# A change to a kernel

A Trainium2 kernel in raw Bass. Each change is traced through the code before it is run; then its result is given, and at the end why.

## The inputs

From the reference program:

~~~python
kernel_name = 'mk_adaln_ffn_d1_seqx_r2_74cfd7'
~~~

The reference program's inputs, by name, type and shape:

~~~text
x: float32 [16, 512, 512]
itok_B_0_6: int32 [16]
L0_cond_down_w: float32 [8, 512, 128]
L0_cond_down_b: float32 [8, 128]
L0_cond_up_w: float32 [8, 128, 512]
L0_cond_up_b: float32 [8, 512]
L0_cond_ln_g: float32 [8, 512]
L0_cond_ln_b: float32 [8, 512]
L0_ffn_w_gate: float32 [1536, 512]
L0_ffn_w_up: float32 [1536, 512]
L0_ffn_w_down: float32 [512, 1536]
~~~

## The kernel

This version passes the check below. Parts that the changes do not touch are left out, as marked.

~~~python
import concourse.bass as bass
from concourse import mybir
from contextlib import ExitStack
F32, F16, BF16 = mybir.dt.float32, mybir.dt.float16, mybir.dt.bfloat16
I16, U16, I32, U32 = mybir.dt.int16, mybir.dt.uint16, mybir.dt.int32, mybir.dt.uint32
ALU = mybir.AluOpType
ACT = mybir.ActivationFunctionType
AX = mybir.AxisListType
P = 128
B, S, H = 16, 512, 512
KB = 128
I = 1536
HK = H // P
ST = S // P
TILE = HK * S
NB = 4
CH = NB * S
CPB = I // P // NB
NCH = B * CPB
SL = 1536
NSL = 4
NG = 3
GP = I // NG
BLK = 32
NS = I * H // BLK // P
# ... lines 26 to 33 left out
NSG = B // 2 * NG
HS = SL // 2
# ... lines 36 to 42 stand in the diff
def adaln_ffn(nc, x, xT, ids, wd_dn, wu_dn, upb, cols, wnat, wtr, out):
    s_scr = nc.dram_tensor("s_scr", (2, P, NS), F32).ap()
    r_scr = nc.dram_tensor("r_scr", (2, P, NS), F32).ap()
    gate_scr = nc.dram_tensor("gate_scr", (NCH, P, CH), F32).ap()
# ... lines 47 to 53 stand in the diff
        def sem(name):
            return ctx.enter_context(nc.semaphore(name))
# ... lines 56 to 58 left out
        AEND = A0 + 46080
        hmem = sb("hmem", [P, AEND // 4], F32)
# ... lines 61 to 80 left out
        def carve(mem, at, cols_, dt):
            size = 2 if dt in (F16, I16, U16, BF16) else 4
            v = mem[:, at // 4:(at + cols_ * size) // 4]
            return v if dt == F32 else v.bitcast(dt)
# ... lines 85 to 87 left out
        R2, R3, R4 = range(2), range(3), range(4)
# ... lines 89 to 94 left out
        wu_hi, wu_lo = [carve(hmem, 65536 + n * 24576, NSL * SL, F16).rearrange("p (a b) -> p a b", b=SL)
                        for n in range(2)]
        assert A0 == slot(B)
# ... lines 98 to 111 stand in the diff
        def by_kt(v, kt):
# ... lines 113 to 167 left out
        def o_both(n):
            return o_mem[n % 9].rearrange("p (v m) -> p v m", v=2)
        def t_both(p, c):
# ... lines 171 to 181 stand in the diff
        halves = [slice(q * CH // 2, (q + 1) * CH // 2) for q in range(2)]
        pz, py, ptr = 0, [1, 2, 3], 4
        part_ps = psum[:, ptr:ptr + 4, :].rearrange("p (q a) n -> p q a n", q=2)
        part_ps = [part_ps[:, :, 0, :], part_ps[:, :, 1, 0:3 * P]]
# ... lines 186 to 192 stand in the diff
        ids_in = sem("ids_in")
# ... lines 194 to 199 left out
        prep_in, prep_q, filler_ok = pair("prep_in"), sem("prep_q"), sem("filler_ok")
        part_f16, part_tr, part_hi_ok, part_evac = sem("part_f16"), sem("part_tr"), sem("part_hi_ok"), sem("part_evac")
        prep_w, prep_hi, prep_lo = sem("prep_w"), sem("prep_hi"), sem("prep_lo")
# ... lines 203 to 211 left out
        p_done = {n: sem("p_done%d" % n) for n in range(1, 8)}
        c1_ok, u2_ok, u4_ok = sem("c1_ok"), sem("u2_ok"), sem("u4_ok")
        c11_ok, c12_ok, c21_ok, c22_ok = sem("c11_ok"), sem("c12_ok"), sem("c21_ok"), sem("c22_ok")
        g_abs, g_stored, wdn_out, wdn_in = sem("g_abs"), pair("g_stored"), sem("wdn_out"), sem("wdn_in")
# ... lines 216 to 218 left out
        hi2_ok, split2_ok = sem("hi2_ok"), sem("split2_ok")
# ... lines 220 to 226 left out
        e_in, e_pin = [sem("e_in%d" % n) for n in range(3)], pair("e_pin")
# ... lines 228 to 247 stand in the diff
        m_order = (1, 6, 2, 5, 7, 3, 4)
        m_first = (1, 2, 6, 5, 7, 3, 4)
        def m_count(i, k_):
            return 7 * i + (m_order if i else m_first).index(k_) + 1
        def mh_count(i, k_):
            return 7 * i - 2 + m_order.index(k_) + 1 if i else m_first.index(k_) - 1
# ... lines 254 to 266 stand in the diff
        def quadrant(i, kh, u):
            at = (2 * i + u) * TILE + kh * TILE // 2
            return hq[:, at:at + TILE // 2]
        def wait(engine, semaphore, value):
            if not (isinstance(value, int) and value <= 0):
                engine.wait_ge(semaphore, value)
# ... lines 273 to 279 left out
        def _(sp):
# ... lines 281 to 305 left out
            def load_y(b):
# ... lines 307 to 309 left out
                    sp.wait_ge(bias_out, 16)
# ... lines 311 to 336 stand in the diff
            load_col(0)
# ... lines 338 to 382 left out
            for n in range(NSG - 1):
# ... lines 384 to 388 left out
                if n in (6, 7):
# ... lines 390 to 406 stand in the diff
            for p in range(2):
# ... lines 408 to 412 left out
            sp.wait_ge(g_abs, 4 * (NSG - 1))
            load_gate(1, 1, gin_in)
# ... lines 415 to 423 stand in the diff
                for p in range(2):
# ... lines 425 to 434 left out
            def up_chunk(n, m, uses, last):
                store_raw(n, m, u_evac, up_scr, u_stored, uses)
                sp.wait_ge(gg_ok, n + 1)
# ... lines 438 to 457 stand in the diff
            sp.wait_ge(gg_ok, NCH)
            sp.dma_start(g_scr[NCH - 1], gg[1]).then_inc(gg_stored[1], 16)
            for q in range(2):
                sp.wait_ge(u_evac[1], NCH // 2 + q)
                sp.dma_start(up_scr[NCH - 1][:, halves[q]], raw[1][:, halves[q]]).then_inc(u_stored[1], 16)
# ... lines 463 to 481 left out
            def load_x(i, kind):
                q = 4 * i + kinds.index(kind)
                wait(sp, x_moved[q % XR], 32 * (q // XR))
                sp.dma_start(xr[q % XR], quadrant_of(xT, i, kind)).then_inc(x_moved[q % XR], 16)
            for n in range(2, NCH):
                sp.wait_ge(e_uq, n - 1)
                load_up(n)
                wait(sp, e_oq, n - 2)
                load_gate_product(n)
                i, r = n // 6, n % 6
                if n == 3:
                    load_x(0, "c11")
                    load_x(0, "c21")
                if n == 5:
# ... lines 496 to 507 stand in the diff
        @block.gpsimd
        def _(pool):
# ... lines 510 to 524 left out
            def part_values(p):
# ... lines 526 to 528 left out
                nc.gpsimd.tensor_tensor(tiles(nat[0][p]), tiles(part_16[p % 2]),
                                        scale.to_broadcast([P, NB, H // BLK, BLK]), ALU.mult).then_inc(prep_w, 1)
            def part_lower(p):
                pool.wait_ge(prep_hi, p + 1)
                for kt in range(2):
# ... lines 534 to 554 stand in the diff
                nc.gpsimd.tensor_tensor(rr[b % 2], ve[b % 2], nhalf, ALU.pow).then_inc(rstd_ok, 1)
            nc.gpsimd.memset(nhalf, -0.5).then_inc(const_ok, 1)
            pool.wait_ge(const_ok, 10)
            for b in range(B):
# ... lines 559 to 563 left out
                if b == 2:
# ... lines 565 to 585 stand in the diff
                pad(i, "c12")
        @block.scalar
        def _(act):
            def part_float(p):
                act.wait_ge(prep_q, p + 1)
                nc.scalar.activation(part_16[p % 2], part_q[p % 2], ACT.Copy).then_inc(part_f16, 1)
            def part_upper(p):
                act.wait_ge(prep_w, p + 1)
                for kt in range(2):
                    hi = part_half(p, kt, 0).rearrange("p (a c) -> p a c", c=P)
                    last = nc.scalar.activation(hi, by_kt(nat[0][p], kt), ACT.Copy)
                last.then_inc(prep_hi, 1)
            def evac_round(p, kt):
                act.wait_ge(part_tr, 2 * p + kt + 1)
# ... lines 600 to 612 stand in the diff
                wait(act, y_done, 4 * b - 4)
# ... lines 614 to 678 left out
            def upper_m(i, k_):
# ... lines 680 to 686 left out
                else:
                    n = {5: 1, 6: 2, 7: 3, 4: 4}[k_]
                    act.wait_ge(t_ok, t_count(i, n))
                    src = (t_next if i else t_first)[(n - 1) % 2]
                    nc.scalar.activation(m_hi[k_], src, ACT.Copy, scale=0.25).then_inc(mh_ok, 1)
            for n in range(NSG):
                i, part = n // NG, n % NG
# ... lines 694 to 701 stand in the diff
                    quant_h(3)
                elif part == 0:
# ... lines 704 to 723 left out
                if part == 2 and n < NSG - 1:
                    upper_m(i + 1, 2)
                    upper_m(i + 1, 5)
# ... lines 727 to 734 stand in the diff
            nc.scalar.activation(k("fsig"), k("qf"), ACT.Sigmoid).then_inc(fsig_ok, 1)
            act.wait_ge(flag_ok, 1)
            flag = act.value_load(flag_sb[0:1, 0:1], min_val=0, max_val=1)
            def gate_sigmoid(n, p, uses, arrived, qdone, u_free, g_free, sdone):
                act.wait_ge(arrived[p], 16 * uses + 16)
                wait(act, g_free, n)
# ... lines 741 to 755 left out
            def up_chunk(n, m, uses):
                gate_sigmoid(n, m % 2, uses, gin_in, gq_ok, su_ok, gg_ok, sig_ok)
                evac(n, m, uses, u_mm, u_red, u_stored, u_evac)
                act.wait_ge(u_evac[m % 2], uses + 1)
                wait(act, u_red[(m + 1) % 2], uses + m % 2)
                nc.scalar.activation(up_abs, raw[m % 2], ACT.Abs).then_inc(up_abs_ok, 1)
# ... lines 762 to 783 left out
            def quant_up(n):
                act.wait_ge(e_pin[n % 2], 16 * (n // 2) + 16)
                wait(act, e_split, n - 2)
                nc.scalar.activation(uq[n % 3], pin2[n % 2], ACT.Identity, scale=k("cu")).then_inc(e_uq, 1)
# ... lines 788 to 790 left out
            for q in range(2):
                act.wait_ge(top_in[q], 32)
                nc.scalar.activation(u_top[:, halves[q]], p_top[:, halves[q]], ACT.Abs, scale=k("cu")).then_inc(d_uq, 1)
# ... lines 794 to 796 left out
            with act.If(flag2 > 0):
                with act.Fori(0, NCH) as i:
# ... lines 799 to 874 stand in the diff
                if i + 2 < B // 2:
                    quant_up(n0 + 6)
            store_out(B // 2 - 1, "c12")
            for g in R2:
                act.wait_ge(d_out, NQ + g)
                act.dma_start(quadrant_of(out, B // 2 - 1, "c21")[:, g, :], xr[(NQ - 1) % XR][:, g, :]).then_inc(
                    x_moved[(NQ - 1) % XR], 16)
        @block.vector
        def _(dve):
            count = [0]
            def link(ins):
                count[0] += 1
                ins.then_inc(kstep, 1)
                dve.wait_ge(kstep, count[0])
# ... lines 889 to 903 left out
            def scales_second(group, m0, ms):
# ... lines 905 to 913 left out
                for m in range(ms):
                    last = V.tensor_scalar(sn[:, m * NS:(m + 1) * NS], sc[:, m * NS:(m + 1) * NS],
                                           k("F%d" % (m0 + m)), None, ALU.mult)
                last.then_inc(scales_ok, 1)
            def part_quant(p):
                scale = nat_r[0][:, p * 64:(p + 1) * 64].rearrange("p (i b) -> p i b", i=NB).unsqueeze(3)
                wait(dve, prep_w, p - 1)
# ... lines 921 to 936 stand in the diff
                hi, lo = [wgs[:, 2 * p + kt, n * 1792:(n + 1) * 1792].rearrange("p (q c) -> p q c", q=2) for n in range(2)]
                V.scalar_tensor_tensor(lo[:, :, 0:512], part_ps[0], 4.0, hi[:, :, 0:512], ALU.mult, ALU.subtract)
                V.scalar_tensor_tensor(lo[:, :, 512:896], part_ps[1], 1.0, hi[:, :, 512:896],
                                       ALU.mult, ALU.subtract).then_inc(part_evac, 1)
            V.memset(k("mg"), 1536.0)
            V.memset(k("mh"), -24576.0)
            V.memset(carve(hmem, 0, S, BF16), 0.0).then_inc(filler_ok, 1)
# ... lines 944 to 1089 left out
            for n in range(NSG):
# ... lines 1091 to 1105 left out
                else:
# ... lines 1107 to 1120 left out
                    if n == NSG - 1:
                        dve.wait_ge(p_done[6], 2 * NSG)
# ... lines 1123 to 1127 left out
                if n == 8:
# ... lines 1129 to 1139 stand in the diff
                elif part == 0:
                    lower_m(i, 4)
                if part == 2 and n < NSG - 1:
# ... lines 1143 to 1193 left out
            def up_chunk(n, m, uses):
                h = m % 2
                sig_u(n, sig_ok, su_ok)
                wait(dve, gg_stored[h], 16 * uses)
                V.scalar_tensor_tensor(gg[h], gq, k("cG"), su16, ALU.mult, ALU.mult).then_inc(gg_ok, 1)
                dve.wait_ge(gg_ok, n + 1)
                if isinstance(n, int):
                    dve.wait_ge(u_evac[h], uses + 1)
                else:
                    dve.wait_ge(up_abs_ok, n + 1)
                V.tensor_reduce(umax[:, bass.ds(n, 1)], raw[h], AX.X, ALU.max, apply_absolute_value=True)
                if isinstance(n, int):
                    dve.wait_ge(up_abs_ok, n + 1)
                V.tensor_tensor_reduce(up_abs, gg[h], up_abs, 1.0, 0.0, ALU.mult, ALU.max, gu_max[:, 0:1]).then_inc(u_red[h], 1)
                dve.wait_ge(u_red[h], uses + 1)
                V.tensor_scalar(rmax[:, bass.ds(n, 1)], gu_max[:, 0:1], 1.0, None, ALU.mult).then_inc(u_rmax, 1)
# ... lines 1210 to 1246 left out
            link(V.tensor_tensor(k("sfu"), k("sf"), k("su"), ALU.mult))
            link(V.tensor_scalar(k("nb"), k("rf"), NEG_BOUND, 0.5, ALU.mult, ALU.add))
            link(V.scalar_tensor_tensor(k("near"), rall[:, NCH:NCH + 1], k("nb"), top[:, 1:2], ALU.mult, ALU.max))
            link(V.tensor_scalar(k("gap"), k("near"), top[:, 0:1], k("cu"), ALU.subtract, ALU.mult))
            V.tensor_scalar(flag2_sb[:, :], k("gap"), MARGIN, None, ALU.is_ge).then_inc(flag2_ok, 1)
# ... lines 1252 to 1271 left out
            V.tensor_tensor(k("om"), omax[:, NCH:NCH + 1], omax[:, NCH + 1:NCH + 2], ALU.max).then_inc(om_ok, 1)
            dve.wait_ge(oma_ok, 1)
            link(V.tensor_tensor(k("om"), k("oma"), k("sfu"), ALU.mult))
# ... lines 1275 to 1281 stand in the diff
                V.scalar_tensor_tensor(uq[n % 3], gin2[n % 3], k("cO"), uq[n % 3], ALU.mult, ALU.mult).then_inc(e_oq, 1)
            def lower_o(n):
# ... lines 1284 to 1291 stand in the diff
                    at_end = v.stop == CH
                    quant = V.scalar_tensor_tensor(q, gin2[n % 3][:, v], k("cO"), q, ALU.mult, ALU.mult)
                    if at_end:
                        quant.then_inc(e_oq, 1)
# ... lines 1296 to 1309 stand in the diff
                b12, b22 = [o_both(6 * i + 3 + c)[:, :, v] for v in halves]
                dst, a, b, op = {1: (other, b12, b11, ALU.subtract), 2: (chain, chain, b11, ALU.add),
# ... lines 1312 to 1319 stand in the diff
                    dve.wait_ge(d_t, dt_count(i, 3, c))
                    dve.wait_ge(p_done[7], used(i, c))
                if n == 4:
                    dve.wait_ge(d_t, dt_count(i, 2, c))
                    dve.wait_ge(p_done[6], used(i, c))
                V.tensor_tensor(dst, a, b, op).then_inc(d_t, 1)
# ... lines 1326 to 1377 stand in the diff
                combine_o(i, 2, 0)
                if more:
                    lower_o(n0)
# ... lines 1381 to 1402 left out
        def _(pe):
# ... lines 1404 to 1504 left out
            def product(n, k_):
# ... lines 1506 to 1510 left out
                for g in range(2):
# ... lines 1512 to 1526 left out
                    for kt in range(2):
# ... lines 1528 to 1533 left out
                        last = T.matmul(bank[:, g, :], lo, mh, start=False, stop=(kt == 1), skip_group_check=chained)
                    last.then_inc(p_done[k_], 1)
            for n in range(NSG):
                for k_ in (1, 2, 6, 5, 7, 3) if n == 0 else (1, 4, 6, 2, 5, 7, 3):
                    product(n - 1 if k_ == 4 else n, k_)
# ... lines 1539 to 1560 stand in the diff
                    src = t_both(1 - i % 2 if k_ == 5 else i % 2, c)
                bank = {1: x_bank, 6: x_bank, 5: x_bank, 7: y_bank, 4: y_bank, 2: z_bank, 3: w_bank}[k_]
# ... lines 1563 to 1577 stand in the diff
                        mh, ml = [src[:, part, j * S:(j + 1) * S] for part in R2]
                        first, end = c == 0 and j == 0 and not chained, c == CPB - 1 and j == 1
                        T.matmul(bank[:, g, :], hi, mh, start=first, stop=False, skip_group_check=chained)
                        T.matmul(bank[:, g, :], hi, ml, start=False, stop=False, skip_group_check=chained)
                        last = T.matmul(bank[:, g, :], lo, mh, start=False, stop=end, skip_group_check=chained)
                    if g == 1 or c == CPB - 1:
                        last.then_inc(p_done[k_], 1)
# ... lines 1585 to 1601 stand in the diff
                whole_product(i, 3)
            whole_product(B // 2 - 1, 4)
# ... lines 1604 to 1645 left out
~~~

## The check

Each version is built for the chip and then run in the instruction-level simulator with its race detector on. The run must end, and the outputs must be finite and agree with the reference within bounds. A version can fail by a data race, a semaphore race, a deadlock, NaN or inf, wrong values, a read of memory that it has not written, or a refusal by the build. The simulator fills memory that was never written with NaN and refuses most reads of bytes that still belong to an earlier tile.

## Change 1, to the kernel above

~~~diff
--- before.py
+++ after.py
@@ -36,7 +36,7 @@
 NUH = 2 * NSL
 NU = 12
 UC = 4 * P
-MC = 7 * P
+MC = 8 * P
 NQ = 2 * B
 XR = 6
 MARGIN = -36000.0
@@ -47,7 +47,7 @@
     up_scr = nc.dram_tensor("up_scr", (NCH, P, CH), F32).ap()
     b_scr = nc.dram_tensor("b_scr", (upb.shape[0], PARTS, H), BF16).ap()
     g_scr = nc.dram_tensor("g_scr", (NCH, P, CH), I16).ap()
-    wdn_scr = nc.dram_tensor("wdn_scr", (NU, P, 2 * MC), F16).ap()
+    wdn_scr = nc.dram_tensor("wdn_scr", (P, NU * UC), F32).ap()
     with ExitStack() as ctx:
         def sb(name, shape, dt):
             return ctx.enter_context(nc.sbuf_tensor(name, shape, dt))
@@ -98,14 +98,11 @@
         prep_at, prep_i = (77824, 102400), (77824 + 9216, 77824 + 10752)
         prep = [[carve(hmem, prep_at[p] + n * 3072, HS, F32) for n in range(3)] + [carve(hmem, prep_i[p], HS, I16)]
                 for p in R2]
-        mats = [carve(hmem, prep_at[p], MC, F32) for p in R2]
-        unit_r, unit_s = [[carve(hmem, prep_at[p] + 3584 + n * 2048, UC, F32) for p in R2] for n in R2]
-        unit_q = [carve(hmem, prep_i[p], UC, I16) for p in R2]
-        unit_lo, unit_hi = [[carve(hmem, prep_at[p] + 3584 + n * 2048, MC, F16) for p in R2] for n in R2]
+        mats = carve(hmem, 128000, MC, F32)
         def blocks_of(v):
             return v.rearrange("p (a c) -> p a c", c=P)
-        def mat(p, n):
-            return mats[p][:, n * P:(n + 1) * P]
+        def mat(n):
+            return mats[:, n * P:(n + 1) * P]
         nat = [[carve(hmem, at + p * 8192, 2048, F32) for p in R3] for at in (slot(11), 65536)]
         part_16 = [carve(hmem, slot(15 - p), NB * H, F16) for p in R2]
         part_q = [w.bitcast(I16) for w in part_16]
@@ -171,11 +168,12 @@
             return carve(hmem, 65536 + p * 24576 + c * 4096, CH, F16).rearrange("p (v m) -> p v m", v=2)
         xr = [mem3(hmem, M0 + 16384 + n * 4096, 2, S) for n in range(XR)]
         carry = [mem3(wgf, 16384, 2, S), mem3(hmem, 114688, 2, S)]
-        wd_at = [77824 + 3584 * n for n in range(3)] + [102400 + 3584 * n for n in range(3)] + [3584 * n for n in range(6)]
-        wd_third = [carve(hmem, wd_at[n], m * 2 * MC, F16).rearrange("p (u c) -> p u c", u=m) for n, m in ((0, 3), (3, 3), (6, 6))]
-        wd_mat = {1: 4, 2: 2, 3: 6, 4: 0, 5: 1, 6: 3, 7: 5}
+        wd_at = [77824 + 4096 * n for n in range(3)] + [102400 + 4096 * n for n in range(3)] + [4096 * n for n in range(6)]
+        wd_unit = [carve(hmem, at, 2 * MC, F16) for at in wd_at]
+        wd_mat = {"A11": 4, "A12": 2, "A21": 6, "A22": 0, 1: 4, 2: 2, 3: 7, 4: 0, 5: 1, 6: 3, 7: 5}
         def wd(e, g, k_, part):
-            return carve(hmem, wd_at[2 * e + g] + part * 2 * MC + wd_mat[k_] * 2 * P, P, F16)
+            at = part * MC + wd_mat[k_] * P
+            return wd_unit[2 * e + g][:, at:at + P]
         psum = ctx.enter_context(nc.psum_tensor("psum", [P, 8, 512], F32))
         half = [psum[:, 4 * p:4 * p + 4, :] for p in range(2)]
         half1 = [h.rearrange("p a n -> p (a n)") for h in half]
@@ -186,7 +184,7 @@
         z_bank, w_bank, x_bank, y_bank = [psum[:, 2 * n:2 * n + 2, :] for n in range(4)]
         names = ("smax0 smax1 smax2 sall0 sall1 sall2 F0 F1 F2 Fi0 Fi1 Fi2 hm hma sh rh "
                  "gm gp gma gpa shg sg rg cq qf fsig fu fpos fm fma fsel sf rf cG sgn um uma shu su ru cu "
-                 "om oma sfu so ro cO cD gap nb near mg mh").split()
+                 "om oma sfu so ro cO cD cE gap nb near mg mh").split()
         def k(n, w=1):
             a = names.index(n)
             return K[:, a:a + w]
@@ -228,20 +226,13 @@
         e_uq, e_oq, e_hi, e_split, e_first = sem("e_uq"), sem("e_oq"), sem("e_hi"), sem("e_split"), sem("e_first")
         e_up, d_t, d_copy, d_add, d_out = sem("e_up"), sem("d_t"), sem("d_copy"), sem("d_add"), sem("d_out")
         x_moved = [sem("x_moved%d" % n) for n in range(XR)]
-        prep_s = sem("prep_s")
+        unit_s, unit_ok, e_mm = sem("unit_s"), sem("unit_ok"), sem("e_mm")
         quant_at = {4 + 2 * p: p for p in range(NG)}
         values_at = {5 + 2 * p: p for p in range(NG)}
         lower_at = {6 + 2 * p: p for p in range(NG)}
         round_at = {8 + r: (r // 2, r % 2) for r in range(2 * NG)}
         quant_dve, quant_act = (0, 2, 6, 14), (1, 3, 7, 15, 13, 5, 12, 4, 8, 9, 10, 11)
-        items_at = {12 + 3 * n + c: t for n in range(2) for c, t in enumerate(((4 * n,), (4 * n + 1, 4 * n + 2), (4 * n + 3,)))}
-        items_at[17] = (NUH - 1, NUH)
-        items_at.update({18 + n: (NUH + 2 * n + 1, NUH + 2 * n + 2) for n in range(5)})
-        items_at[NSG - 1] = (NUH + NU - 1,)
-        def early_items(n):
-            return items_at.get(n, ())[:1]
-        def late_items(n):
-            return items_at.get(n, ())[1:]
+        halves_at = {12 + 3 * n + c: h for n in range(4) for c, h in enumerate(((4 * n,), (4 * n + 1, 4 * n + 2), (4 * n + 3,)))}
         def half_slice(w, h):
             return w[:, h // 2, h % 2 * HS:(h % 2 + 1) * HS]
         maxima_at = {4: (0, 1), 5: (2,), 6: (3,), 7: (4, 5)}
@@ -254,13 +245,15 @@
         def t_count(i, n):
             return 4 * i + n
         def used(i, c):
-            return 2 * NSG + 4 * i + (1, 2, 4)[c]
+            return 2 * NSG + 4 * (i - 1) + (1, 2, 4)[c]
         def ready(i, g):
-            return 2 * NSG + 4 * i + 3 + g
+            return 2 * NSG + 4 * (i - 1) + 3 + g
         kinds = ("c11", "c22", "c12", "c21")
         pads = ("c11", "c21", "c22", "c12")
+        def out_count(i, kind):
+            return 4 * i + (kinds if i else pads).index(kind) + 1
         def dt_count(i, n, c):
-            return 12 * i + 3 * ((3, 1, 2, 4) if i else (3, 2, 1, 4)).index(n) + c + 1
+            return 12 * (i - 1) + 3 * (3, 1, 2, 4).index(n) + c + 1
         def quadrant_of(v, i, kind):
             h = {"1": 0, "2": 2 * P}[kind[1]]
             return v[2 * i + int(kind[2]) - 1, h:h + 2 * P, :].rearrange("(k p) t -> p k t", p=P)
@@ -311,26 +304,27 @@
                 sp.dma_start(bup[b % 2], b_scr[bass.ds(p, 1)].rearrange("a r n -> (a r) n")).then_inc(in_y[b % 2], 16)
             def load_x_in(b):
                 sp.dma_start(xin[b % 4], x[b].rearrange("(t p) h -> p t h", p=P)).then_inc(in_x[b % 4], 16)
-            def load_item(t):
-                p = t % 2
-                if t >= 2:
-                    sp.wait_ge(prep_lo, NG + t - 1)
-                if t >= NUH + 2:
-                    spill_unit(t - 2 - NUH)
-                    sp.wait_ge(wdn_out, 32 * (t - 1 - NUH))
-                if t < NUH:
-                    s, cs, (w, r, s_) = t // 2, slice(t % 2 * HS, (t % 2 + 1) * HS), prep[p][:3]
-                    sp.dma_start(w, wtr[s][:, cs]).then_inc(prep_in[p], 16)
-                else:
-                    s, cs, r, s_ = NSL + (t - NUH) // 3, slice((t - NUH) % 3 * UC, ((t - NUH) % 3 + 1) * UC), unit_r[p], unit_s[p]
-                    sp.dma_start(blocks_of(mats[p])[:, 0:7:2, :], blocks_of(wtr[s][:, cs])).then_inc(prep_in[p], 16)
-                for dst, rows in ((r, r_rows), (s_, s_rows)):
+            def load_half(h):
+                s, cs, p = h // 2, slice(h % 2 * HS, (h % 2 + 1) * HS), h % 2
+                if h >= 2 and h < NUH + 2:
+                    sp.wait_ge(prep_lo, NG + h - 1)
+                if h >= NUH + 2:
+                    spill_half(h - 2)
+                    sp.wait_ge(wdn_out, 16 * (h - 1 - NUH))
+                sp.dma_start(prep[p][0], wtr[s][:, cs]).then_inc(prep_in[p], 16)
+                for dst, rows in ((prep[p][1], r_rows), (prep[p][2], s_rows)):
                     for q in range(4):
                         sp.dma_start(dst[32 * q:32 * q + 32, :],
                                      rows[s, q, cs].partition_broadcast(BLK)).then_inc(prep_in[p], 16)
-            def spill_unit(d):
-                for n, src in enumerate((unit_hi[d % 2], unit_lo[d % 2])):
-                    sp.dma_start(wdn_scr[d][:, n * MC:(n + 1) * MC], src).then_inc(wdn_out, 16)
+            def spill_half(h):
+                sp.wait_ge(prep_w, NG + h + 1)
+                at = (h - NUH) * HS
+                sp.dma_start(wdn_scr[:, at:at + HS], prep[h % 2][0]).then_inc(wdn_out, 16)
+            def load_unit(d):
+                if d >= NU // 2:
+                    sp.wait_ge(split2_ok, 6)
+                wait(sp, unit_ok, d)
+                sp.dma_start(blocks_of(mats)[:, 0:7:2, :], blocks_of(wdn_scr[:, d * UC:(d + 1) * UC])).then_inc(wdn_in, 16)
             load_xT(0)
             sp.wait_ge(ids_in, 16)
             load_wd(0)
@@ -390,17 +384,14 @@
                     load_blocks(1, 2, ((0,), (1, 2))[n - 6])
                 if n == 11:
                     spill_scales()
-                    load_item(0)
-                    load_item(1)
-                for t in early_items(n - 1):
-                    load_item(t + 2)
+                    load_half(0)
+                    load_half(1)
+                for h in halves_at.get(n - 1, ()):
+                    load_half(h + 2)
                 if n > 0:
                     store_gate(n - 1, 0)
-                for t in late_items(n - 1):
-                    load_item(t + 2)
             store_gate(NSG - 2, 1)
-            for t in early_items(NSG - 2):
-                load_item(t + 2)
+            load_half(2 * NUH - 1)
             store_gate(NSG - 2, 0)
             for q in (2, 5):
                 sp.wait_ge(p_done[q], 2 * NSG)
@@ -415,9 +406,8 @@
             store_gate(NSG - 1, 1)
             store_gate(NSG - 1, 0)
             sp.wait_ge(g_stored[1], 16 * NCH // 2)
-            for d in (NU - 2, NU - 1):
-                sp.wait_ge(prep_lo, NG + NUH + d + 1)
-                spill_unit(d)
+            for h in (2 * NUH - 2, 2 * NUH - 1):
+                spill_half(h)
             sp.wait_ge(flag_ok, 1)
             flag = sp.value_load(flag_sb[0:1, 0:1], min_val=0, max_val=1)
             with sp.If(flag > 0):
@@ -438,20 +428,17 @@
                 if not last:
                     load_gate(n + 2, m % 2, gin_in)
                 sp.dma_start(g_scr[bass.ds(n, 1)].rearrange("a p n -> p (a n)"), gg[m % 2]).then_inc(gg_stored[m % 2], 16)
-            sp.wait_ge(wdn_out, 32 * NU)
-            for n in range(2):
-                sp.dma_start(wd_third[n], wdn_scr[3 * n:3 * n + 3].rearrange("u p c -> p u c")).then_inc(wdn_in, 16)
-            with sp.Fori(0, B // 2 - 1) as i:
-                for m in range(6):
-                    up_chunk(6 * i + m, m, 3 * i + m // 2, False)
+            sp.wait_ge(wdn_out, 16 * NUH)
+            for n in range(NCH - 1):
+                up_chunk(n, n % 2, n // 2, n == NCH - 2)
+                if n % 3 == 0 and n // 3 < NU:
+                    load_unit(n // 3)
             def load_up(n):
+                if n == 0:
+                    sp.wait_ge(unit_ok, NU)
                 sp.dma_start(pin2[n % 2], up_scr[n]).then_inc(e_pin[n % 2], 16)
             def load_gate_product(n):
                 sp.dma_start(gin2[n % 3], g_scr[n]).then_inc(e_in[n % 3], 16)
-            sp.wait_ge(split2_ok, 6)
-            sp.dma_start(wd_third[2], wdn_scr[6:NU].rearrange("u p c -> p u c")).then_inc(wdn_in, 16)
-            for m in range(5):
-                up_chunk(42 + m, m, 21 + m // 2, m >= 4)
             sp.wait_ge(gq_ok, NCH)
             load_gate_product(0)
             load_up(0)
@@ -496,12 +483,12 @@
                     load_x(0, "c22")
                     load_x(0, "c12")
                 if i > 0 and r == 2:
+                    if i > 1:
+                        load_x(i - 1, "c21")
                     load_x(i, "c11")
                     load_x(i, "c22")
                 if i > 0 and r == 5:
                     load_x(i, "c12")
-                if i > 1 and r == 0:
-                    load_x(i - 1, "c21")
             load_x(B // 2 - 1, "c21")
             for n in range(XR):
                 sp.wait_ge(x_moved[n], 32 * len(range(n, NQ, XR)) + 16 * (n == (NQ - 1) % XR))
@@ -534,21 +521,22 @@
                     blocks = [part_half(p, kt, n).rearrange("p (a c) -> p a c", c=P) for n in range(2)]
                     last = nc.gpsimd.tensor_tensor(blocks[1], by_kt(nat[0][p], kt), blocks[0], ALU.subtract)
                 last.then_inc(prep_lo, 1)
-            def w_lower(t):
-                if t >= NUH:
-                    p, d = t % 2, t - NUH
-                    pool.wait_ge(prep_w, NG + t + 1)
-                    nc.gpsimd.tensor_tensor(mat(p, 1), mat(p, 6), mat(p, 0), ALU.add).then_inc(prep_s, 1)
-                    nc.gpsimd.tensor_tensor(mat(p, 5), mat(p, 4), mat(p, 6), ALU.subtract).then_inc(prep_s, 1)
-                    pool.wait_ge(prep_s, 4 * d + 1)
-                    nc.gpsimd.tensor_tensor(mat(p, 3), mat(p, 1), mat(p, 4), ALU.subtract).then_inc(prep_s, 1)
-                    pool.wait_ge(prep_s, 4 * d + 3)
-                    nc.gpsimd.tensor_tensor(mat(p, 6), mat(p, 2), mat(p, 3), ALU.subtract).then_inc(prep_s, 1)
-                    src, hi, lo = mats[p], unit_hi[p], unit_lo[p]
-                else:
-                    src, (hi, lo) = prep[t % 2][0], [half_slice(w, t) for w in (wu_hi, wu_lo)]
-                pool.wait_ge(prep_hi, NG + t + 1)
-                nc.gpsimd.tensor_tensor(lo, src, hi, ALU.subtract).then_inc(prep_lo, 1)
+            def w_lower(h):
+                pool.wait_ge(prep_hi, NG + h + 1)
+                nc.gpsimd.tensor_tensor(half_slice(wu_lo, h), prep[h % 2][0], half_slice(wu_hi, h), ALU.subtract).then_inc(prep_lo, 1)
+            def unit_sums(d):
+                hi, lo = [wd_unit[d][:, n * MC:(n + 1) * MC] for n in range(2)]
+                pool.wait_ge(wdn_in, 16 * d + 16)
+                nc.gpsimd.tensor_tensor(mat(1), mat(6), mat(0), ALU.add).then_inc(unit_s, 1)
+                nc.gpsimd.tensor_tensor(mat(5), mat(4), mat(6), ALU.subtract).then_inc(unit_s, 1)
+                pool.wait_ge(unit_s, 5 * d + 1)
+                nc.gpsimd.tensor_tensor(mat(3), mat(1), mat(4), ALU.subtract).then_inc(unit_s, 1)
+                pool.wait_ge(unit_s, 5 * d + 3)
+                nc.gpsimd.tensor_tensor(mat(7), mat(2), mat(3), ALU.subtract).then_inc(unit_s, 1)
+                pool.wait_ge(unit_s, 5 * d + 4)
+                nc.gpsimd.tensor_copy(hi, mats).then_inc(unit_s, 1)
+                pool.wait_ge(unit_s, 5 * d + 5)
+                nc.gpsimd.tensor_tensor(lo, mats, hi, ALU.subtract).then_inc(unit_ok, 1)
             def rstd(b):
                 pool.wait_ge(var_ok, b + 1)
                 wait(pool, yn_ok, b - 1)
@@ -565,21 +553,23 @@
                     all_max(smax_ok, 1, k("smax0"), k("sall0"), sall_ok)
             all_max(hm_ok, 1, k("hm"), k("hma"), hma_ok)
             all_max(smax_ok, 2, k("smax1", 2), k("sall1", 2), sall_ok)
-            for t in range(NUH + NU):
-                w_lower(t)
+            for h in range(NUH):
+                w_lower(h)
             all_max(gm_ok, 1, k("gm", 2), k("gma", 2), gma_ok)
             pool.wait_ge(flag_ok, 1)
             flag = pool.value_load(flag_sb[0:1, 0:1], min_val=0, max_val=1)
             with pool.If(flag > 0):
                 all_max(f_max, 1, k("fm"), k("fma"), f_all)
+            for d in range(NU):
+                unit_sums(d)
             all_max(um_ok, 1, rmax[:, :], rall[:, :], uma_ok)
             all_max(om_ok, 1, k("om"), k("oma"), oma_ok)
             def pad(i, kind):
                 q = 4 * i + kinds.index(kind)
                 pool.wait_ge(x_moved[q % XR], 32 * (q // XR) + 16)
-                pool.wait_ge(d_copy, 6 * i + {"c11": 2, "c21": 4, "c22": 6, "c12": 6}[kind])
+                pool.wait_ge(d_copy, 6 * (i - 1) + {"c11": 2, "c21": 4, "c22": 6, "c12": 6}[kind])
                 nc.gpsimd.tensor_tensor(xr[q % XR], xr[q % XR], carry[kind == "c21"], ALU.add).then_inc(d_add, 1)
-            for i in range(B // 2):
+            for i in range(1, B // 2):
                 pad(i, "c11")
                 pad(i, "c21")
                 pad(i, "c22")
@@ -600,13 +590,9 @@
                 hi = wgs[:, 2 * p + kt, 0:1792].rearrange("p (q c) -> p q c", q=2)
                 nc.scalar.activation(hi[:, :, 0:512], part_ps[0], ACT.Copy, scale=4.0)
                 nc.scalar.activation(hi[:, :, 512:896], part_ps[1], ACT.Copy).then_inc(part_hi_ok, 1)
-            def w_upper_u(t):
-                if t < NUH:
-                    act.wait_ge(prep_w, NG + t + 1)
-                    nc.scalar.activation(half_slice(wu_hi, t), prep[t % 2][0], ACT.Copy).then_inc(prep_hi, 1)
-                else:
-                    act.wait_ge(prep_s, 4 * (t - NUH) + 4)
-                    nc.scalar.activation(unit_hi[t % 2], mats[t % 2], ACT.Copy).then_inc(prep_hi, 1)
+            def w_upper_u(h):
+                act.wait_ge(prep_w, NG + h + 1)
+                nc.scalar.activation(half_slice(wu_hi, h), prep[h % 2][0], ACT.Copy).then_inc(prep_hi, 1)
             def relu(b):
                 act.wait_ge(in_c[b % 4], 16 * (b // 4) + 16)
                 act.wait_ge(z_done, b + 1)
@@ -694,8 +680,6 @@
                 if n == 0:
                     quant_h(1)
                 first_copy(n)
-                for t in late_items(n - 1):
-                    w_upper_u(t)
                 if n == 0:
                     upper_m(0, 6)
                     upper_m(0, 5)
@@ -727,8 +711,9 @@
                 if n < 4:
                     for j in ((7, 15), (12, 4), (8, 9), (10, 11))[n]:
                         quant_h(j)
-                for t in early_items(n):
-                    w_upper_u(t)
+                for h in halves_at.get(n, ()):
+                    if h < NUH:
+                        w_upper_u(h)
             act.wait_ge(p_done[7], 2 * NSG)
             upper_h(1, 1)
             act.wait_ge(gma_ok, 2)
@@ -799,76 +784,75 @@
                     quant_top(i)
             def store_out(i, kind):
                 q = 4 * i + kinds.index(kind)
-                act.wait_ge(d_out, q + 1)
+                act.wait_ge(d_out, out_count(i, kind))
                 act.dma_start(quadrant_of(out, i, kind), xr[q % XR]).then_inc(x_moved[q % XR], 16)
             def upper_o(n):
                 i, u, c = n // 6, n // 3 % 2, n % 3
-                if u == 0 and i >= 2:
+                if 9 <= n < 15:
+                    act.wait_ge(e_mm, n - 8)
+                if u == 0 and i >= 3:
                     act.wait_ge(d_t, dt_count(i - 2, 1, c))
                     act.wait_ge(p_done[3], used(i - 2, c))
-                if u == 1 and i >= 1:
+                if u == 1 and i >= 2:
                     act.wait_ge(d_t, dt_count(i - 1, 4, c))
                     act.wait_ge(p_done[1], used(i - 1, c))
                     act.wait_ge(p_done[2], used(i - 1, c))
                 act.wait_ge(e_oq, n + 1)
                 hi = o_both(n)[:, 0, :]
                 nc.scalar.activation(hi, uq[n % 3], ACT.Identity, scale=1.0 / 64.0, bias=k("mg")).then_inc(e_up, 1)
-                act.wait_ge(e_up, n - 2)
+                act.wait_ge(e_up, n - 5)
                 nc.scalar.activation(hi, hi, ACT.Identity, scale=16.0, bias=k("mh")).then_inc(e_hi, 1)
             def carry_out(i, n):
                 k_ = (1, 6, 5)[n]
                 if n == 0:
-                    wait(act, d_add, 4 * i)
+                    wait(act, d_add, 4 * (i - 1))
                 if n == 1:
-                    wait(act, d_add, 4 * i - 2)
+                    wait(act, d_add, 4 * (i - 1) - 2)
                 if n == 2:
-                    act.wait_ge(d_add, 4 * i + 1)
+                    act.wait_ge(d_add, 4 * (i - 1) + 1)
                 for g in R2:
                     act.wait_ge(p_done[k_], ready(i, g))
                     nc.scalar.activation(carry[n == 1][:, g, :], x_bank[:, g, :], ACT.Identity, scale=k("cD")).then_inc(d_copy, 1)
             act.wait_ge(gg_ok, NCH)
-            for n in range(2, 5):
+            for n in range(2, 9):
                 quant_up(n)
-            carry_out(0, 0)
-            quant_up(5)
-            for n in range(3, 6):
+            upper_o(6)
+            upper_o(7)
+            quant_up(9)
+            upper_o(8)
+            quant_up(10)
+            quant_up(11)
+            store_out(0, "c11")
+            store_out(0, "c21")
+            for n in range(9, 12):
                 upper_o(n)
-            for n in range(6, 9):
-                quant_up(n)
-            for i in range(B // 2):
+            quant_up(12)
+            for i in range(1, B // 2):
                 n0, more = 6 * i + 6, i + 1 < B // 2
-                if i > 0:
-                    if more:
-                        quant_up(n0 + 1)
-                        quant_up(n0 + 2)
+                if more:
+                    quant_up(n0 + 1)
+                    quant_up(n0 + 2)
+                if i == 1:
+                    store_out(0, "c22")
+                    store_out(0, "c12")
+                else:
                     store_out(i - 1, "c12")
                     store_out(i - 1, "c21")
-                    if more:
-                        upper_o(n0)
-                    carry_out(i, 0)
-                    if more:
-                        upper_o(n0 + 1)
-                        quant_up(n0 + 3)
-                        upper_o(n0 + 2)
-                        quant_up(n0 + 4)
-                        quant_up(n0 + 5)
-                    store_out(i, "c11")
+                if more:
+                    upper_o(n0)
+                carry_out(i, 0)
+                if more:
+                    upper_o(n0 + 1)
+                    quant_up(n0 + 3)
+                    upper_o(n0 + 2)
+                    quant_up(n0 + 4)
+                    quant_up(n0 + 5)
+                store_out(i, "c11")
                 carry_out(i, 1)
-                if i == 0:
-                    upper_o(n0)
-                    upper_o(n0 + 1)
-                elif more:
+                if more:
                     upper_o(n0 + 3)
                     upper_o(n0 + 4)
                 carry_out(i, 2)
-                if i == 0:
-                    upper_o(n0 + 2)
-                    quant_up(n0 + 3)
-                    store_out(0, "c11")
-                    upper_o(n0 + 3)
-                    quant_up(n0 + 4)
-                    quant_up(n0 + 5)
-                    upper_o(n0 + 4)
                 if more:
                     upper_o(n0 + 5)
                 store_out(i, "c22")
@@ -921,16 +905,11 @@
                 V.tensor_tensor(part_q[p % 2].rearrange("p (i b e) -> p i b e", i=NB, e=BLK),
                                 nat[0][p].rearrange("p (i b e) -> p i b e", i=NB, e=BLK),
                                 scale.to_broadcast([P, NB, H // BLK, BLK]), ALU.mult).then_inc(prep_q, 1)
-            def w_quant_u(t):
-                p = t % 2
-                dve.wait_ge(prep_in[p], 144 * (t // 2) + 144)
-                if t < NUH:
-                    pw, pr, ps_, pq = prep[p]
-                else:
-                    pw = mats[p].rearrange("p (a c) -> p a c", c=P)[:, 0:7:2, :]
-                    pr, ps_, pq = [blocks_of(v[p]) for v in (unit_r, unit_s, unit_q)]
+            def w_quant_u(h):
+                pw, pr, ps_, pq = prep[h % 2]
+                dve.wait_ge(prep_in[h % 2], 144 * (h // 2) + 144)
                 V.tensor_tensor(pq, pw, pr, ALU.mult).then_inc(prep_q, 1)
-                dve.wait_ge(prep_q, NG + t + 1)
+                dve.wait_ge(prep_q, NG + h + 1)
                 V.tensor_tensor(pw, pq, ps_, ALU.mult).then_inc(prep_w, 1)
             def lower_round(p, kt):
                 dve.wait_ge(part_hi_ok, 2 * p + kt + 1)
@@ -1129,11 +1108,9 @@
                     scales_first(1, 1, 2, 9)
                 if n == 10:
                     scales_second(1, 1, 2)
-                for t in early_items(n):
-                    w_quant_u(t)
+                for h in halves_at.get(n, ()):
+                    w_quant_u(h)
                 c22(n)
-                for t in late_items(n):
-                    w_quant_u(t)
                 if n == 0:
                     lower_m(0, 4)
                     quant_h(14)
@@ -1275,7 +1252,8 @@
             link(V.tensor_scalar(k("so"), k("om"), 1.0 / QA, TINY, ALU.mult, ALU.max))
             link(V.reciprocal(k("ro"), k("so")))
             link(V.tensor_tensor(k("cO"), k("sfu"), k("ro"), ALU.mult))
-            link(V.scalar_tensor_tensor(k("cD"), k("so"), 4.0, k("Fi2"), ALU.mult, ALU.mult))
+            link(V.tensor_tensor(k("cE"), k("so"), k("Fi2"), ALU.mult))
+            link(V.tensor_scalar(k("cD"), k("cE"), 4.0, None, ALU.mult))
             def quant_o(n):
                 dve.wait_ge(e_in[n % 3], 16 * (n // 3) + 16)
                 dve.wait_ge(e_uq, n + 1)
@@ -1284,8 +1262,8 @@
                 dve.wait_ge(e_hi, n + 1)
                 V.scalar_tensor_tensor(o_both(n)[:, 1, :], uq[n % 3], 0.25, o_both(n)[:, 0, :],
                                        ALU.mult, ALU.subtract).then_inc(e_split, 1)
-            def whole_o(n, parts):
-                dve.wait_ge(e_in[n % 3], 16)
+            def plain_o(n, parts):
+                dve.wait_ge(e_in[n % 3], 16 * (n // 3) + 16)
                 dve.wait_ge(e_uq, n + 1)
                 for v in parts:
                     q, hi, lo = uq[n % 3][:, v], o_both(n)[:, 0, v], o_both(n)[:, 1, v]
@@ -1296,14 +1274,13 @@
                         dve.wait_ge(e_oq, n + 1)
                     else:
                         link(quant)
-                    link(V.tensor_scalar(hi, q, 1.0 / 64.0, 1536.0, ALU.mult, ALU.add))
-                    upper = V.tensor_scalar(hi, hi, 16.0, -24576.0, ALU.mult, ALU.add)
+                    upper = V.tensor_copy(hi, q)
                     if at_end:
                         upper.then_inc(e_hi, 1)
                         dve.wait_ge(e_hi, n + 1)
                     else:
                         link(upper)
-                    V.scalar_tensor_tensor(lo, q, 0.25, hi, ALU.mult, ALU.subtract).then_inc(e_split if at_end else e_first, 1)
+                    V.tensor_tensor(lo, q, hi, ALU.subtract).then_inc(e_split if at_end else e_first, 1)
             def combine_o(i, n, c):
                 chain, other = t_both(i % 2, c), t_both(1 - i % 2, c)
                 b11, b21 = [o_both(6 * i + c)[:, :, v] for v in halves]
@@ -1312,8 +1289,8 @@
                                  3: (chain, b22, b12, ALU.subtract), 4: (chain, b21, chain, ALU.subtract)}[n]
                 if n in (1, 3):
                     dve.wait_ge(e_split, 6 * i + 3 + c + 1)
-                    if i == 0:
-                        dve.wait_ge(p_done[1], used(0, 0))
+                    if i == 1:
+                        dve.wait_ge(e_mm, 1)
                     else:
                         dve.wait_ge(p_done[4 if n == 1 else 5], used(i - 1, c))
                 if n == 2:
@@ -1326,52 +1303,51 @@
             def result(i, kind, parts=(slice(0, 2),)):
                 q = 4 * i + kinds.index(kind)
                 bank, k_ = {"c11": (z_bank, 2), "c22": (y_bank, 7), "c12": (w_bank, 3), "c21": (y_bank, 4)}[kind]
-                dve.wait_ge(d_add, 4 * i + pads.index(kind) + 1)
+                dve.wait_ge(d_add, 4 * (i - 1) + pads.index(kind) + 1)
                 for g in parts:
                     dve.wait_ge(p_done[k_], ready(i, g.stop - 1))
                     V.scalar_tensor_tensor(xr[q % XR][:, g, :], bank[:, g, :], k("cD"), xr[q % XR][:, g, :],
                                            ALU.mult, ALU.add).then_inc(d_out, 1)
-            whole_o(0, halves)
-            whole_o(1, halves)
-            whole_o(2, [slice(0, CH)])
-            quant_o(3)
-            quant_o(4)
-            lower_o(3)
-            combine_o(0, 3, 0)
-            quant_o(5)
-            lower_o(4)
-            combine_o(0, 3, 1)
-            lower_o(5)
-            combine_o(0, 3, 2)
-            for n in (2, 1):
-                for c in range(CPB):
-                    combine_o(0, n, c)
+            def plain_result(kind):
+                bank = {"c11": z_bank, "c21": y_bank, "c12": w_bank, "c22": x_bank}[kind]
+                q = kinds.index(kind)
+                dve.wait_ge(x_moved[q], 16)
+                dve.wait_ge(e_mm, CPB if kind[2] == "1" else 2 * CPB)
+                V.scalar_tensor_tensor(xr[q], bank, k("cE"), xr[q], ALU.mult, ALU.add).then_inc(d_out, 1)
+            plain_o(0, halves)
+            for n in range(1, 6):
+                plain_o(n, [slice(0, CH)])
             quant_o(6)
-            combine_o(0, 4, 0)
-            combine_o(0, 4, 1)
             quant_o(7)
-            combine_o(0, 4, 2)
             lower_o(6)
-            result(0, "c11")
             quant_o(8)
             lower_o(7)
-            result(0, "c22")
             lower_o(8)
+            plain_result("c11")
+            plain_result("c21")
             quant_o(9)
             quant_o(10)
             lower_o(9)
+            combine_o(1, 3, 0)
             quant_o(11)
             lower_o(10)
+            combine_o(1, 3, 1)
             lower_o(11)
+            combine_o(1, 3, 2)
+            for c in range(CPB):
+                combine_o(1, 1, c)
+            plain_result("c22")
+            plain_result("c12")
             for i in range(1, B // 2):
                 n0, more = 6 * i + 6, i + 1 < B // 2
-                result(i - 1, "c12")
-                for c in range(CPB):
-                    combine_o(i, 3, c)
-                combine_o(i, 1, 0)
-                combine_o(i, 1, 1)
-                result(i - 1, "c21")
-                combine_o(i, 1, 2)
+                if i > 1:
+                    result(i - 1, "c12")
+                    for c in range(CPB):
+                        combine_o(i, 3, c)
+                    combine_o(i, 1, 0)
+                    combine_o(i, 1, 1)
+                    result(i - 1, "c21")
+                    combine_o(i, 1, 2)
                 if more:
                     quant_o(n0)
                     quant_o(n0 + 1)
@@ -1539,22 +1515,36 @@
             product(NSG - 1, 4)
             pe.wait_ge(prep_lo, NG + NUH)
             ffn(wu_hi, wu_lo, split2_ok, u_evac, u_mm, ((c11_ok, c12_ok), (u4_ok, c21_ok)), u_half_mm)
-            pe.wait_ge(wdn_in, 48)
+            pe.wait_ge(unit_ok, NU)
             pe.wait_ge(u_evac[0], NCH // 2)
             with pe.Fori(0, 24):
                 for _ in range(4):
                     keep_busy(0, wu_hi[:, 0, 0:P], wu_hi[:, 0, 0:S])
             for p in range(2):
                 pe.wait_ge(u_evac[p], NCH // 2 + p)
-            def out_count(i, kind):
-                return 4 * i + kinds.index(kind) + 1
+            def plain_chunk(u, c):
+                n, parts = 3 * u + c, halves if u == 0 and c == 0 else [slice(0, CH)]
+                banks = ((z_bank, "A11", "A12"), (y_bank, "A21", "A22")) if u == 0 else ((x_bank, "A21", "A22"), (w_bank, "A11", "A12"))
+                for kh in R2:
+                    if n == 0 and kh == 0:
+                        pe.wait_ge(e_first, 1)
+                    else:
+                        pe.wait_ge(e_split, n + 1)
+                    for bank, *left in banks:
+                        for g in R2:
+                            for j in R2:
+                                hi, lo = [wd(2 * c + j, g, left[kh], part) for part in R2]
+                                at = kh * CH // 2 + j * S
+                                mh, ml = [o_both(n)[:, part, at:at + S] for part in R2]
+                                first, end = c == 0 and kh == 0 and j == 0, c == CPB - 1 and kh == 1 and j == 1
+                                T.matmul(bank[:, g, :], hi, mh, start=first, stop=False)
+                                T.matmul(bank[:, g, :], hi, ml, start=False, stop=False)
+                                last = T.matmul(bank[:, g, :], lo, mh, start=False, stop=end)
+                last.then_inc(e_mm, 1)
             def down_step(i, k_, c):
                 if k_ in (1, 2, 3):
                     n, off = 6 * i + 3 * (k_ == 3) + c, 0 if k_ == 1 else CH // 2
-                    if k_ == 1 and n < 2:
-                        pe.wait_ge(e_first, n + 1)
-                    else:
-                        pe.wait_ge(e_split, n + 1)
+                    pe.wait_ge(e_split, n + 1)
                     src = o_both(n)[:, :, off:off + CH // 2]
                 else:
                     pe.wait_ge(d_t, dt_count(i, {5: 1, 6: 2, 7: 3, 4: 4}[k_], c))
@@ -1563,15 +1553,17 @@
                 chained = k_ in (6, 5, 4)
                 for g in R2:
                     if c == 0:
-                        if k_ == 1:
-                            wait(pe, d_copy, 6 * i - 1 + g)
+                        if k_ == 1 and i == 1:
+                            pe.wait_ge(d_out, out_count(0, "c22"))
+                        if k_ == 1 and i > 1:
+                            pe.wait_ge(d_copy, 6 * (i - 1) - 1 + g)
                         if k_ == 6:
-                            pe.wait_ge(d_copy, 6 * i + 1 + g)
+                            pe.wait_ge(d_copy, 6 * (i - 1) + 1 + g)
                         if k_ == 5:
-                            pe.wait_ge(d_copy, 6 * i + 3 + g)
+                            pe.wait_ge(d_copy, 6 * (i - 1) + 3 + g)
                         if k_ == 4:
                             pe.wait_ge(d_out, out_count(i, "c22"))
-                        if k_ in (2, 3, 7) and i > 0:
+                        if k_ in (2, 3, 7):
                             pe.wait_ge(d_out, out_count(i - 1, {2: "c11", 3: "c12", 7: "c21"}[k_]))
                     for j in R2:
                         hi, lo = [wd(2 * c + j, g, k_, part) for part in R2]
@@ -1585,17 +1577,17 @@
             def whole_product(i, k_):
                 for c in range(CPB):
                     down_step(i, k_, c)
-            for c in range(CPB):
-                down_step(0, 1, c)
-                down_step(0, 2, c)
-            whole_product(0, 7)
-            whole_product(0, 6)
-            whole_product(0, 5)
-            whole_product(0, 3)
+            for u in R2:
+                for c in range(CPB):
+                    plain_chunk(u, c)
             for i in range(1, B // 2):
-                whole_product(i - 1, 4)
-                whole_product(i, 1)
-                whole_product(i, 7)
+                if i > 1:
+                    whole_product(i - 1, 4)
+                    whole_product(i, 1)
+                    whole_product(i, 7)
+                else:
+                    whole_product(i, 7)
+                    whole_product(i, 1)
                 whole_product(i, 2)
                 whole_product(i, 6)
                 whole_product(i, 5)
~~~

### Trace

1. Hunks in order.
   - Constants: `MC` 7P→8P. `wdn_scr` becomes (P, 6144) F32.
   - Memory: one `mats` at hmem 128000. `wd_unit` is 4096 B each, and `wd_mat` gains A11..A22. `cE` joins `names`.
   - Semaphores: `unit_s`, `unit_ok`, `e_mm` replace `prep_s`. `halves_at` replaces `items_at`.
   - Counts: `used`, `ready`, `dt_count` are shifted by one pair; `out_count` moves up from the PE block and takes the `pads` order for pair 0.
   - SP: `load_half`, `spill_half`, `load_unit`; the up loop is unrolled; `load_x` for c21 moves.
   - Pool: `unit_sums`; pads start at i=1.
   - ACT: `w_upper_u` only for h<8; `upper_o`, `carry_out`, stores reordered.
   - DVE: `plain_o`, `plain_result`. PE: `plain_chunk`, pair 1 order.

2. Half schedule. NSG=24, NUH=8, HS=768. `halves_at` maps 12:(0), 13:(1,2), 14:(3), ..., 21:(12), 22:(13,14), 23:(15). SP loads 0 and 1 at n=11, half 2 at n=13, half 14 at n=22, half 15 after the loop. All 16 are loaded once. For h=9, `prep_lo` ≥ NG+8 is the last `w_lower`, so no wait exceeds the total. For h=10, `spill_half(8)` waits `prep_w` NG+9, then `wdn_out` 16. Halves 14 and 15 spill last, giving 128 = `16 * NUH`. The load overwrites `prep` only after its spill landed, and r and s were read before `prep_w`. Each half makes 9 DMAs, 144 on `prep_in`, as the wait expects.

3. Does DVE at n=13 stall by taking half 2 before `c22(13)`? Load 2 needs `w_lower(0)`, so ACT's `w_upper_u(0)` at the end of its n=12 body, and SP's earlier stores. What those bodies wait on is partly left out; no printed line makes n=12 depend on `c22(13)`.

4. Unit sums. `blocks_of(mats)[:, 0:7:2, :]` fills blocks 0, 2, 4, 6. Then 1=6+0, 5=4-6, 3=1-4 after `5 * d + 1`, 7=2-3 after `5 * d + 3`, the copy after `5 * d + 4`, the residue after `5 * d + 5`. Five `unit_s` per unit match. All eight blocks are written before `tensor_copy(hi, mats)`. SP waits `unit_ok` ≥ d before reloading, and the wait on `wdn_in` 16d+16 has one DMA in flight. With A11=4, A12=2, A21=6, A22=0 the sums are A21+A22, A11-A21, S1-A11, A12-S2, and product 3 now reads block 7, where the last lands.

5. Memory of `mats` and `wd_unit`. Units 0..5 lie at 77824..90112 and 102400..114688, units 6..11 at 0..24576. t buffers are 65536..77824 and 90112..102400, carry starts at 114688, so these do not overlap. Prep bytes are free once `wdn_out` reached 128. Bytes 0..24576 are six images of `hq` (4096 B each), and `load_unit` waits `split2_ok` 6 from d=6. `mats` covers 128000..132096; other owners there are in left-out lines. `load_up(0)` waits `unit_ok` NU, which covers later `pin2` writes if they share it.

6. Does SP hang at n=18 on `split2_ok` 6, where the wait formerly stood after chunk 41? Six images are pairs 0..2, needed by chunks 0..17, and the wait follows chunk 18. If the count is per image it is met by then; the increments are left out, so this remains a modest doubt.

7. The unrolled up loop: n=0..46, `n % 2`, `n // 2`, last at 46. Gate loads reach 47 at n=45. Units load at n=0,3,...,33, twelve in all. Pool runs them before `um_ok`, so no cycle appears.

8. Plain products. Chunk u=0 accumulates z from A11·b11 and A12·b21, y from A21 and A22; u=1 gives x = c22 and w = c12. `plain_result` reads z, y, w, x in the same roles. `start` is true once per bank (c=0, kh=0, j=0), and each matmul covers the full 512 columns. The stop falls at c=2, kh=1, j=1. Up-phase banks are released by the `u_evac` waits. `plain_o` stores unscaled q and its residue; the factor `cE` without 4 fits, while the later path holds q/4 and uses `cD` = 4·`cE`.

9. Reuse of `o_mem`, nine slots. `upper_o(9)` overwrites o(0) and waits `e_mm` 1; `upper_o(14)` overwrites o(5) and waits 6. n=15 overwrites o(6): i=2, u=1, waits on `dt_count(1, 4, c)` and products 1 and 2. n=18 overwrites o(9): i=3, waits for combination 1 and product 3. `e_up` starts at n=6, so `n - 5` is right.

10. ACT and DVE order. `quant_up(8)` needs `e_split` 6, set by `plain_o(5)`. `upper_o(6)`, `upper_o(7)` need `e_oq` 7 and 8, issued before `lower_o(6)`. `quant_up(9)` needs `e_split` 7, from `lower_o(6)`, whose `e_hi` 7 ACT has already issued. `upper_o(8)` follows, then `lower_o(8)` permits `quant_up(11)`. `plain_result("c11")` waits `e_mm` 3, which needs only splits 1..3. The stores then free `upper_o(9)` and DVE's `lower_o(9)`. No cycle.

11. `d_out` order: c11, c21, c22, c12 give 1..4, matching `out_count(0, ...)` through `pads`. Later pairs use `kinds`: c11, c22, c12, c21 as 5..8. PE product 7 of pair 1 waits 2 before y; product 1 waits 3 before x. Products 2 and 3 wait 1 and 4. `p_done` grows 4 per product from pair 1, so `used(1, 2)` = 2·NSG+4.

12. `x_moved`. At n=11, c12 of pair 1 (q=6) waits for c11 of pair 0 to be stored, and ACT reaches that after `quant_up(11)`, whose load precedes. At n=14, `load_x(1, "c21")` (q=7) waits for the store of c22, which follows `quant_up(14)`; load 14 is issued first. At n=20, q=11 waits on q=5's store at the end of ACT's pair 1. The last c21 is loaded after the loop. Pool's pad order c11, c21, c22 can still advance.

13. t buffers at `wu_hi`: `combine_o(1, 3, 0)` waits `e_mm` 1. The Trainium skill says matmuls complete in program order, so `keep_busy` reads and the up product have ended.

14. Weighing: counts and roles agree wherever printed. The riskiest new access is `mats` at 128000 during the up phase, which the `load_up` wait closes for `pin2`; the remaining doubts are unseen neighbours and `split2_ok`. The forecast is a pass.

Verdict before the run: it passes the check (chance of passing: 74 in 100).

### Result

The version passed the check. It also gave the right result on a Trainium2 chip.

## Why change 1 passed

A near version failed with a data race:

~~~text
RaceCondition: Single-core race (core 0)
WRITE(hmem) without proper synchronization with prior op READ(hmem) which is Pool instruction #130, but this WRITE is only synchronized with Pool instructions through #124. The current op is SDMA packets on HWDGE queue of SP (qSPDynamicHW) engines 0,1,2,3,4,5,6,7,8,9,10,11,12,13,14,15 (#467 on engine 0).
Prior Instruction I-2128 :  PL TensorTensor wait:S[unit_s]>=60 out=[dt.float16@hmem_set+11264:[[90624, 128], [1, 1024]]] in=[dt.float32@hmem_set+32000:[[45312, 128], [1, 1024]], dt.float16@hmem_set+10240:[[90624, 128], [1, 1024]]] op=AluOpType.subtract  update:S[unit_ok]++1
[cut]
~~~

From that version to this one:

~~~diff
--- before.py
+++ after.py
@@ -435,4 +435,6 @@
                     load_unit(n // 3)
             def load_up(n):
+                if n == 0:
+                    sp.wait_ge(unit_ok, NU)
                 sp.dma_start(pin2[n % 2], up_scr[n]).then_inc(e_pin[n % 2], 16)
             def load_gate_product(n):
~~~

The easiest place to break is the reuse of `hmem` just after Pool finishes the last unit. `load_unit(11)` makes SP wait for `unit_ok` 11, so SP's queue knows only that units 0 to 10 are done. The later waits printed before `load_up(0)`, such as `sp.wait_ge(gq_ok, NCH)`, are on other semaphores and do not carry unit 11. Inside `load_up`, `if n == 0: sp.wait_ge(unit_ok, NU)` closes that gap before the first `pin2` load.

The near version lacks exactly that wait, and its message fits. The prior op waits `unit_s` >= 60, which is 5 * 11 + 5, so it is the last subtraction of unit 11. It reads float32 element 32000, which is byte 128000, the `mats` buffer, and also the unit's `hi` at byte 20480. The write is ordered only through Pool #124, while the read is #130: one unit of six Pool instructions is missing.

The message does not name the destination. It is likely a `pin2` load, since the added wait in `load_up` is the only difference; the address of `pin2` is left out.

The rule, from the message, is that a DMA write must be ordered after an earlier read of the same bytes. The code supplies that order with `unit_ok`.

The trace in hindsight. The forecast was right. Step 5 decided it, noting that `load_up(0)` waits `unit_ok` NU, and step 14 named `mats` with that line. Step 5 leaves the overlap with `pin2` conditional, because its address is left out; the near version's race makes the overlap likely.

Step 13 is false in "t buffers at `wu_hi`: `combine_o(1, 3, 0)`": its destination is `t_both(1, 0)`, at 65536 + 24576 = 90112, which is `wu_lo`. The ordering by `e_mm` 1 and in-order matmuls still holds.

Step 6 guessed how `split2_ok` counts, and step 3 rested partly on left-out lines. The pass settles in the simulator that neither hangs.

To carry over. When a per-unit loop reuses one staging buffer and its loader waits only for the previous unit, check that the next DMA to write those bytes waits for the last unit's completion count, here `unit_ok` at `NU` rather than 11.
